# A change to a kernel

A Trainium2 kernel in raw Bass. Each change is traced through the code before it is run; then its result is given, and at the end why.

## The inputs

The reference program's inputs, by name, type and shape:

~~~text
x: float32 [16, 128, 128]
ctx_1024: float32 [16, 128, 128]
L0_attn_Wq: float32 [128, 128]
L0_attn_bq: float32 [128]
L0_attn_Wk: float32 [128, 128]
L0_attn_bk: float32 [128]
L0_attn_Wv: float32 [128, 128]
L0_attn_bv: float32 [128]
L0_attn_Wo: float32 [128, 128]
L0_attn_bo: float32 [128]
L0_xattn_Wq: float32 [128, 128]
L0_xattn_Wk: float32 [128, 128]
L0_xattn_Wv: float32 [128, 128]
L0_xattn_bv: float32 [128]
L0_xattn_Wo: float32 [128, 128]
L0_xattn_bo: float32 [128]
L0_ffn_router_w1: float32 [128, 128]
L0_ffn_router_w2: float32 [128, 16]
L0_ffn_w1: float32 [16, 128, 256]
L0_ffn_w2: float32 [16, 128, 256]
L0_ffn_w3: float32 [16, 256, 128]
~~~

## The kernel

This version passes the check below.

~~~python
import numpy as np
import concourse.bass as bass
from concourse import mybir
from contextlib import ExitStack
B, S, D = 16, 128, 128
H, HD = 16, 8
E, CAP, F = 16, 32, 256
HT = 4
NG = B // HT
MT = F // 128
EPS = 1e-5
SCALE = HD ** -0.5
MASKED = -1e30
RSQRT_MAGIC = 1597463007
NEWTON = 3
LOW_BITS = 12
C_ID, C_IOTA = 0, 128
C_END = C_IOTA + CAP
WQ, WK, WV, WO, XQ, XK, XV, XO, RW1 = range(9)
BV, BO, XBV, XBO = range(4)
def constants():
    c = np.zeros((128, C_END), np.float32)
    c[:, C_ID:C_ID + 128] = np.eye(128)
    p = np.arange(128)
    c[:, C_IOTA:C_IOTA + CAP] = np.arange(1, CAP + 1)
    own = np.zeros((128, HT), np.float32)
    own[p, (p // HD) % HT] = 1.0
    q, k = p[:, None], p[None, :]
    causal = np.where(k <= q, 0.0, MASKED)
    strict = np.where((k < q) | ((q == 0) & (k == 0)), 0.0, MASKED)
    return np.concatenate([c, own], 1), np.stack([np.eye(128), causal, strict], 1).astype(np.float32)
def decoder_kernel(nc, x, ctx_t, consts, masks, weights, bias_cols, bias_rows, rw2, expert_w, scratch, out):
    f32, f32r, bf16, i32 = mybir.dt.float32, mybir.dt.float32r, mybir.dt.bfloat16, mybir.dt.int32
    ALU, ACT, AX = mybir.AluOpType, mybir.ActivationFunctionType, mybir.AxisListType
    ctx = ExitStack()
    with ctx:
        def sb(name, shape, dt=f32):
            return ctx.enter_context(nc.sbuf_tensor(name, shape, dt))
        def ps(name, shape):
            return ctx.enter_context(nc.psum_tensor(name, shape, f32))
        def sem(name):
            return ctx.enter_context(nc.semaphore(name))
        resid = sb("resid", [128, B, 128])
        kv = sb("kv", [128, 4 * B * 128])
        q_parts = kv[:, 0:1024].rearrange("p (s t) -> p s t", s=2)
        k_parts = kv[:, 1024:2048].rearrange("p (s t) -> p s t", s=2)
        ctx_all = kv[:, 2048:4096].rearrange("p (g t) -> p g t", g=NG)
        vt = kv[:, 4096:6144].rearrange("p (b k) -> p b k", b=B)
        late = sb("late", [128, B * 4 * 128])
        q_stack = [sb(f"q_stack{b}", [128, 4, 128]) for b in range(HT)]
        k_stack = late[:, 0:4096].rearrange("p (r g b t) -> p r g b t", r=2, g=4, b=HT)
        work = sb("work", [128, 8192])
        cst = sb("cst", [128, C_END + HT])
        maskf = sb("maskf", [128, 3, 128])
        ident = cst[:, C_ID:C_ID + 128]
        iota = cst[:, C_IOTA:C_IOTA + CAP]
        own = cst[:, C_END:C_END + HT]
        ident_b = sb("ident_b", [128, 128], bf16)
        mask_b = [sb(f"mask_b{i}", [128, HT, 128], bf16) for i in range(2)]
        wt = sb("wt", [128, 9, 128])
        wo_own = [sb(f"wo_own{i}", [128, HT, 128]) for i in range(2)]
        bcol = sb("bcol", [128, 2])
        bq_scaled = sb("bq_scaled", [128, 1])
        brow = sb("brow", [128, 4, 128])
        table_in = sb("table_in", [128, 1])
        table_out = sb("table_out", [128, 6])
        rw2p = sb("rw2p", [128, 32])
        keys_bd = [sb(f"keys_bd{r}", [128, 4, HT, 128], f32r) for r in range(2)]
        values = [sb(f"values{r}", [128, 128]) for r in range(2)]
        probs = [work[:, 4096 + 1024 * u:5120 + 1024 * u].rearrange("p (h k) -> p h k", h=8) for u in (0, 1)]
        probs_t = [work[:, 6144 + 512 * i:6656 + 512 * i] for i in range(4)]
        neg_max = [sb(f"neg_max{u}", [128, 8]) for u in range(2)]
        sums = [sb(f"sums{r}", [128, H]) for r in range(2)]
        rec_small = sb("rec_small", [128, H])
        rec = [sb(f"rec{r}", [128, H, HD]) for r in range(2)]
        rec_t = [sb(f"rec_t{r}", [128, 128]) for r in range(2)]
        heads = [sb(f"heads{r}", [128, HT, 128]) for r in range(2)]
        bn6 = sb("bn6", [128, B, 6])
        mv = sb("mv", [128, B, 2])
        var = sb("var", [128, B])
        rs = sb("rs", [128, B])
        tmp = sb("tmp", [128, B])
        rsi = sb("rsi", [128, B], i32)
        normed4 = sb("normed4", [128, HT, 128])
        normed4_t = sb("normed4_t", [128, HT, 128])
        ctx4 = sb("ctx4", [128, HT, 128])
        lneg = sb("lneg", [128, NG])
        zsum = sb("zsum", [128, NG])
        top = sb("top", [128, NG, CAP])
        tsum = sb("tsum", [128, NG])
        ones = sb("ones", [128, NG, 128])
        def by_group(area, i):
            return area[:, 512 * i:512 * i + 512].rearrange("p (g t) -> p g t", g=NG)
        norm_t = [by_group(kv, g) for g in range(NG)]
        hid = [by_group(kv, NG + g) for g in range(NG)]
        probs_e, left, picked = [by_group(kv, 2 * NG + i) for i in range(3)]
        norm = work[:, 0:2048].rearrange("p (b d) -> p b d", b=B)
        place = [by_group(work, 4 + i) for i in range(2)]
        place_t = [by_group(work, 6 + i) for i in range(2)]
        sel = [sb(f"sel{r}", [128, E, CAP]) for r in range(3)]
        selw = [sb(f"selw{r}", [128, E, CAP]) for r in range(2)]
        scatter = late[:, :].rearrange("p (b m t) -> p b m t", b=B, m=4)
        exp_in = kv[:, :].rearrange("p (e b c) -> p e b c", e=E, b=B)
        exp_out = work[:, :].rearrange("p (b m d) -> p b m d", b=B, m=4)
        exp_out_g = work[:, :].rearrange("p (g b m d) -> p g b m d", g=NG, b=HT, m=4)
        ws = [sb(f"ws{r}", [128, 3 * F]) for r in range(4)]
        w1s = [w[:, 0:F] for w in ws]
        w2s = [w[:, F:2 * F] for w in ws]
        w3s = [w[:, 2 * F:3 * F].rearrange("p (m d) -> p m d", m=MT) for w in ws]
        gate_s = [sb(f"gate_s{m}", [128, 512]) for m in range(MT)]
        act_s = [sb(f"act_s{r}", [128, MT, 512]) for r in range(2)]
        y_s = [sb(f"y_s{r}", [128, NG, 128]) for r in range(2)]
        score_p = ps("score_p", [128, 4, HT, 128])
        turn_p = [ps(f"turn_p{i}", [128, HT, 128]) for i in range(2)]
        heads_p = ps("heads_p", [128, HT, 128])
        aux_p = ps("aux_p", [128, HT, 128])
        banks = [score_p[:, i] for i in range(4)] + [turn_p[0][:], turn_p[1][:], heads_p[:], aux_p[:]]
        s_x = [sem(f"s_x{g}") for g in range(NG)]
        s_const = sem("s_const")
        s_ctx = sem("s_ctx")
        s_ctx4 = sem("s_ctx4")
        s_dve_const = sem("s_dve_const")
        s_pool_const = sem("s_pool_const")
        s_stats = sem("s_stats")
        s_rs = sem("s_rs")
        s_n4 = sem("s_n4")
        s_n4t = sem("s_n4t")
        s_n4c = sem("s_n4c")
        s_qp = sem("s_qp")
        s_kp = sem("s_kp")
        s_vp = sem("s_vp")
        s_qk_out = sem("s_qk_out")
        s_split = sem("s_split")
        s_q_written = sem("s_q_written")
        s_k_written = sem("s_k_written")
        s_q_stack = [sem(f"s_q_stack{b}") for b in range(HT)]
        s_k_stack = sem("s_k_stack")
        s_v_out = sem("s_v_out")
        s_biased = sem("s_biased")
        s_keys = sem("s_keys")
        s_v = sem("s_v")
        s_scored = sem("s_scored")
        s_maxed = sem("s_maxed")
        s_exped = sem("s_exped")
        s_rec = sem("s_rec")
        s_rec_turned = sem("s_rec_turned")
        s_rec_copied = sem("s_rec_copied")
        s_turned = sem("s_turned")
        s_turn_copied = sem("s_turn_copied")
        s_turn3_copied = sem("s_turn3_copied")
        s_mixed = sem("s_mixed")
        s_heads = sem("s_heads")
        s_projected = sem("s_projected")
        s_added = sem("s_added")
        s_norm = sem("s_norm")
        s_norm3 = sem("s_norm3")
        s_norm_t = sem("s_norm_t")
        s_norm_tc = sem("s_norm_tc")
        s_hid = sem("s_hid")
        s_hid_s = sem("s_hid_s")
        s_logits = sem("s_logits")
        s_lmax = sem("s_lmax")
        s_lexp = sem("s_lexp")
        s_place = sem("s_place")
        s_place_t = sem("s_place_t")
        s_place_c = sem("s_place_c")
        s_sel = sem("s_sel")
        s_selw = sem("s_selw")
        s_gathered = sem("s_gathered")
        s_gat_copied = sem("s_gat_copied")
        s_scat = sem("s_scat")
        s_scat_copied = sem("s_scat_copied")
        s_w = [sem(f"s_w{r}") for r in range(4)]
        s_gate = sem("s_gate")
        s_value = sem("s_value")
        s_silu = sem("s_silu")
        s_act = sem("s_act")
        s_y = sem("s_y")
        s_yc = sem("s_yc")
        s_yd = [sem(f"s_yd{r}") for r in range(2)]
        s_comb = sem("s_comb")
        s_fin = sem("s_fin")
        s_out = sem("s_out")
        COMBINE_BANKS = (6, 7, 0, 1, 2, 3, 4, 5)
        turn_bank = (None, banks[1], banks[2], banks[4])
        hidden_bank = (banks[3], banks[1], banks[2], banks[5])
        logit_bank = (banks[0], banks[0], banks[0], banks[6])
        STACKED = 16 * 4
        CONSTS = 16 * 6
        block = ctx.enter_context(nc.Block())
        JOBS = 2 * B
        PREPS = JOBS // HT
        def at_least(n, least):
            return not isinstance(n, int) or n >= least
        def steps(engine, step, slot):
            step(0)
            with engine.Fori(1, 3) as k:
                step(k, SELF)
            step(3)
            step(4)
            with engine.Fori(5, 7) as k:
                step(k, CROSS)
            step(7)
            slot(JOBS, 0, PREPS)
            slot(JOBS + 1, 1, PREPS)
        SELF, CROSS = 0, 1
        KEYS, QUERIES, VALUES, TURN = range(4)
        def kind_of(n, kind):
            return kind if not isinstance(n, int) else SELF if n < B else CROSS
        def has_next(k):
            return not isinstance(k, int) or k < PREPS - 1
        def next_kind(k, kind):
            return kind if not isinstance(k, int) else SELF if k + 1 < NG else CROSS
        def batches_of(q, kind):
            return (q if kind == SELF else q - NG) * HT
        def batches_ahead(k, kind):
            return (k + 2) % NG * HT if isinstance(k, int) else ((2 if kind == SELF else 6) - k) * (B - HT)
        def parity(k, kind):
            return k % 2 if isinstance(k, int) else k * -1 + (2 if kind == SELF else 6)
        def next_parity(k, kind):
            return (k + 1) % 2 if isinstance(k, int) else k - (1 if kind == SELF else 5)
        def newton(vector, engine, cols):
            v, y, w = var[:, cols], rs[:, cols], tmp[:, cols]
            for i in range(NEWTON):
                if i > 0:
                    engine.drain()
                vector.tensor_tensor(w, y, y, ALU.mult)
                engine.drain()
                vector.tensor_tensor(w, w, v, ALU.mult)
                engine.drain()
                vector.tensor_scalar(w, w, -0.5, 1.5, ALU.mult, ALU.add)
                engine.drain()
                last = vector.tensor_tensor(y, y, w, ALU.mult)
            return last
        @block.sync
        def _(sp):
            for g in range(NG):
                sp.dma_start(resid[:, HT * g:HT * g + HT, :],
                             x[HT * g:HT * g + HT].rearrange("b s d -> s b d")).then_inc(s_x[g], 16)
                if g == 0:
                    sp.dma_start(cst[:], consts).then_inc(s_const, 16)
                    sp.dma_start(wt[:], weights).then_inc(s_const, 16)
                    sp.dma_start(maskf[:], masks).then_inc(s_const, 16)
                    sp.dma_start(bcol[:], bias_cols).then_inc(s_const, 16)
                    sp.dma_start(brow[:], bias_rows).then_inc(s_const, 16)
            sp.wait_ge(s_pool_const, 1)
            sp.dma_start(rw2p[:, 0:E], rw2).then_inc(s_const, 16)
            sp.dma_start(ctx_all, ctx_t).then_inc(s_ctx, 16)
            def write_parts(q, i):
                sp.wait_ge(s_split, q * 2 + i + 1)
                sp.dma_start(scratch[i], (k_parts, q_parts)[i]).then_inc((s_k_written, s_q_written)[i], 16)
            def stack_keys(q, r):
                if at_least(q, 2):
                    sp.wait_ge(s_keys, q * 4 - 4)
                sp.wait_ge(s_k_written, q * 16 + 16)
                for s in range(4):
                    sp.dma_start(k_stack[32 * s:32 * s + 32, r].rearrange("p g b t -> p g (b t)"),
                                 scratch[KEYS, :, (0, 1, 0, 1)[s], :].rearrange("(g p) t -> p g t", g=4)).then_inc(s_k_stack, 16)
            def stack_queries(q):
                sp.wait_ge(s_q_written, q * 16 + 16)
                for b in range(HT):
                    if at_least(q, 1):
                        sp.wait_ge(s_scored, (q * 4 + b) * 2 - 6)
                    for s in range(4):
                        sp.dma_start(q_stack[b][32 * s:32 * s + 32],
                                     scratch[QUERIES, :, (0, 0, 1, 1)[s], 128 * b:128 * b + 128]
                                     .rearrange("(g p) t -> p g t", g=4)).then_inc(s_q_stack[b], 16)
            def stack(q, r):
                write_parts(q, KEYS)
                stack_keys(q, r)
                write_parts(q, QUERIES)
                stack_queries(q)
            write_parts(0, KEYS)
            write_parts(0, QUERIES)
            stack_keys(0, 0)
            stack_queries(0)
            stack(1, 1)
            with sp.Fori(1, PREPS // 2) as q2:
                for r in range(2):
                    stack(q2 * 2 + r, r)
            def load(e, e4):
                sp.dma_start(ws[e4][:], expert_w[e]).then_inc(s_w[e4], 16)
            def spread(m, e4):
                sp.wait_ge(s_yc, m * 4 + e4 + 1)
                for b4 in range(HT):
                    dst = exp_out_g[CAP * e4:CAP * e4 + CAP, :, b4, m, :]
                    sp.dma_start(dst, y_s[e4 % 2][CAP * b4:CAP * b4 + CAP, :, :]).then_inc(s_yd[e4 % 2], 16)
            for e4 in range(4):
                load(e4, e4)
            with sp.Fori(0, E // 4 - 1) as m:
                for e4 in range(4):
                    sp.wait_ge(s_y, m * 4 + e4 + 1)
                    load(m * 4 + e4 + 4, e4)
                    spread(m, e4)
            for e4 in range(4):
                spread(E // 4 - 1, e4)
            for g in range(NG):
                sp.wait_ge(s_fin, NG + g + 1)
                sp.dma_start(out[HT * g:HT * g + HT].rearrange("b s d -> s b d"),
                             resid[:, HT * g:HT * g + HT, :]).then_inc(s_out, 16)
            sp.wait_ge(s_out, 16 * NG)
        @block.tensor
        def _(pe):
            pe.wait_ge(s_const, CONSTS)
            def piece(q, i, kind, bank):
                wq, wk, wv = (WQ, WK, WV) if kind == SELF else (XQ, XK, XV)
                source = normed4_t if kind == SELF else ctx4
                if i == TURN:
                    pe.wait_ge(s_n4, q + 1)
                    for b in range(HT):
                        last = nc.tensor.transpose(bank[:, b, :], normed4[:, b, :], ident)
                    last.then_inc(s_n4t, 1)
                elif i == QUERIES:
                    pe.wait_ge(s_n4c, q + 1)
                    nc.tensor.matmul(bank, wt[:, wq, :], normed4_t[:], start=True, stop=True).then_inc(s_qp, 1)
                elif i == KEYS:
                    if kind == CROSS:
                        pe.wait_ge(s_ctx4, q - NG + 1)
                    else:
                        pe.wait_ge(s_n4c, q + 1)
                    nc.tensor.matmul(bank, wt[:, wk, :], source[:], start=True, stop=True).then_inc(s_kp, 1)
                else:
                    for b in range(HT):
                        last = nc.tensor.matmul(bank[:, b, :], source[:, b, :], wt[:, wv, :], start=True, stop=True)
                    last.then_inc(s_vp, 1)
            for i, which in enumerate((TURN, KEYS, QUERIES, VALUES)):
                piece(0, which, SELF, banks[i])
            piece(1, TURN, SELF, aux_p[:])
            pe.wait_ge(s_dve_const, 1)
            def score(n, b, u, kind):
                if at_least(n, 1):
                    pe.wait_ge(s_exped, n * 2 + u - 1)
                elif u == 0:
                    pe.wait_ge(s_qk_out, 2)
                    pe.wait_ge(s_v_out, 1)
                if u == 0:
                    pe.wait_ge(s_keys, n + 1)
                    pe.wait_ge(s_q_stack[b], (n - b) * 16 + 64)
                for i in (2 * u, 2 * u + 1):
                    nc.tensor.matmul(score_p[:, i], ident_b[:], mask_b[kind][:], start=True, stop=False)
                    last = nc.tensor.matmul(score_p[:, i], q_stack[b][:, i, :].bitcast(f32r), keys_bd[b % 2][:, i, :, :],
                                            start=False, stop=True)
                last.then_inc(s_scored, 1)
            def turn(n, g):
                if g % 2 == 0:
                    pe.wait_ge(s_exped, n * 2 + g // 2 + 1)
                if g >= 2:
                    pe.wait_ge(s_turn_copied, n * 3 + g - 1)
                elif at_least(n, 1):
                    pe.wait_ge((s_turn_copied, s_turn3_copied)[g], (n * 3, n)[g])
                for j in range(HT):
                    last = nc.tensor.transpose(turn_p[g % 2][:, j, :], probs[g // 2][:, HT * (g % 2) + j, :], ident)
                last.then_inc(s_turned, 1)
            def mix(n, r, g):
                if g == 0:
                    pe.wait_ge(s_v, n + 1)
                    if at_least(n, 1):
                        pe.wait_ge(s_added, n)
                if g < 3:
                    pe.wait_ge(s_turn_copied, n * 3 + g + 1)
                else:
                    pe.wait_ge(s_turn3_copied, n + 1)
                rows = slice(32 * g, 32 * g + 32)
                last = nc.tensor.matmul(heads_p[rows], values[r][:, rows], probs_t[g], start=True, stop=True)
                if g == 3:
                    last.then_inc(s_mixed, 1)
            def turn_rec(n, r, b, k):
                pe.wait_ge(s_rec, n + 1)
                if b == 0 and not (isinstance(k, int) and k == PREPS):
                    pe.wait_ge(s_n4c, k + 2)
                elif not has_next(k):
                    pe.wait_ge(s_rec_copied, n)
                elif b == VALUES + 1:
                    pe.wait_ge(s_v_out, k + 2)
                else:
                    pe.wait_ge(s_qk_out, k * 2 + 2 + b)
                nc.tensor.transpose(aux_p[:, 0, :], rec[r][:].rearrange("p h i -> p (h i)"), ident).then_inc(s_rec_turned, 1)
            def project(n, r, kind):
                pe.wait_ge(s_heads, n + 1)
                for j in range(HT):
                    last = nc.tensor.matmul(heads_p[:, 0, :], heads[r][:, j, :], wo_own[kind][:, j, :],
                                            start=(j == 0), stop=(j == HT - 1))
                last.then_inc(s_projected, 1)
            def slot(n, b, k, kind=None):
                r = b % 2
                has, has1, has2 = not isinstance(n, int) or n < JOBS, at_least(n, 1) and (not isinstance(n, int) or n <= JOBS), at_least(n, 2)
                if has:
                    score(n, b, 0, kind_of(n, kind))
                if has2:
                    project(n - 2, r, kind_of(n - 2 if isinstance(n, int) else n, kind))
                if has1:
                    turn(n - 1, 0)
                    turn(n - 1, 1)
                    turn_rec(n - 1, 1 - r, b, k)
                if has:
                    score(n, b, 1, kind_of(n, kind))
                if has1:
                    mix(n - 1, 1 - r, 0)
                    mix(n - 1, 1 - r, 1)
                    turn(n - 1, 2)
                    turn(n - 1, 3)
                if has_next(k) and has:
                    if has1:
                        pe.wait_ge(s_rec_copied, n)
                    piece(k + 2 if b == TURN else k + 1, b, next_kind(k, kind), aux_p[:])
                if has1:
                    mix(n - 1, 1 - r, 2)
                    mix(n - 1, 1 - r, 3)
            def step(k, kind=None):
                for b in range(HT):
                    slot(k * HT + b, b, k, kind)
            steps(pe, step, slot)
            def turn_tokens(g):
                pe.wait_ge(*((s_norm, g) if g < NG - 1 else (s_norm3, 1)))
                for b in range(HT):
                    last = nc.tensor.transpose(turn_bank[g][:, b, :], norm[:, HT * g + b, :], ident)
                last.then_inc(s_norm_t, 1)
            def hidden(g):
                if g > 0:
                    pe.wait_ge(s_norm_tc, g)
                nc.tensor.matmul(hidden_bank[g], wt[:, RW1, :], (norm_t[g] if g else normed4_t[:]), start=True, stop=True).then_inc(s_hid, 1)
            def logits(g):
                pe.wait_ge(s_hid_s, g + 1)
                for b in range(HT):
                    last = nc.tensor.matmul(logit_bank[g][32 * b:32 * b + 32, g, :], rw2p[:], hid[g][:, b, :],
                                            start=True, stop=True)
                last.then_inc(s_logits, 1)
            pe.wait_ge(s_exped, JOBS * 2)
            hidden(0)
            for g in range(1, NG - 1):
                turn_tokens(g)
            for g in range(1, NG - 1):
                hidden(g)
            for g in range(NG - 1):
                logits(g)
            turn_tokens(NG - 1)
            hidden(NG - 1)
            logits(NG - 1)
            for i in range(2):
                pe.wait_ge(s_place, i + 1)
                for g in range(NG):
                    last = nc.tensor.transpose(banks[1 + i][:, g, :], place[i][:, g, :], ident)
                last.then_inc(s_place_t, 1)
            def gather(b):
                pe.wait_ge(s_sel, b + 1)
                if b >= 2:
                    pe.wait_ge(s_gat_copied, b - 1)
                nc.tensor.matmul(banks[4 + b % 2], norm[:, b, :], sel[b % 3][:], start=True, stop=True).then_inc(s_gathered, 1)
            pe.wait_ge(s_norm, 3)
            gather(0)
            for b in range(B):
                if b < B - 1:
                    gather(b + 1)
                pe.wait_ge(s_selw, b + 1)
                if b >= 2:
                    pe.wait_ge(s_scat_copied, b - 1)
                for m in range(4):
                    last = nc.tensor.transpose(banks[6 + b % 2][:, m, :], selw[b % 2][:, 4 * m:4 * m + 4, :], ident)
                last.then_inc(s_scat, 1)
            def gate_value(e, e4):
                pe.wait_ge(s_w[e4], (e - e4) * 4 + 16)
                for m in range(MT):
                    if not (isinstance(e, int) and e == 0):
                        pe.wait_ge(s_act, e * MT + m - 1)
                    cols = slice(128 * m, 128 * m + 128)
                    nc.tensor.matmul(banks[m], w1s[e4][:, cols], exp_in[:, e], start=True, stop=True).then_inc(s_gate, 1)
                    nc.tensor.matmul(banks[2 + m], w2s[e4][:, cols], exp_in[:, e], start=True, stop=True).then_inc(s_value, 1)
            def outputs(e, e4):
                r = e4 % 2
                pe.wait_ge(s_act, e * MT + MT)
                if not (isinstance(e, int) and e < 2):
                    pe.wait_ge(s_yc, e - 1)
                for g in range(NG):
                    for m in range(MT):
                        last = nc.tensor.matmul(banks[4 + r][:, g, :], act_s[r][:, m, 128 * g:128 * g + 128],
                                                w3s[e4][:, m, :], start=(m == 0), stop=(m == MT - 1))
                last.then_inc(s_y, 1)
            pe.wait_ge(s_gat_copied, B)
            gate_value(0, 0)
            for e4 in range(3):
                gate_value(e4 + 1, e4 + 1)
                outputs(e4, e4)
            with pe.Fori(1, E // 4) as m4:
                for e4 in range(4):
                    gate_value(m4 * 4 + e4, e4)
                    outputs(m4 * 4 + e4 - 1, (e4 + 3) % 4)
            outputs(E - 1, 3)
            def combine(g, bank, ms):
                for b in range(HT):
                    for m in ms:
                        last = nc.tensor.matmul(banks[bank][:, b, :], scatter[:, HT * g + b, m, :], exp_out[:, HT * g + b, m, :],
                                                start=(m == ms[0]), stop=(m == ms[-1]))
                last.then_inc(s_comb, 1)
            pe.wait_ge(s_act, E * MT)
            for r in range(2):
                pe.wait_ge(s_yd[r], 16 * HT * 6)
            pe.wait_ge(s_scat_copied, B)
            for g in range(NG):
                combine(g, COMBINE_BANKS[g], (0, 1, 2))
            for r in range(2):
                pe.wait_ge(s_yd[r], 16 * HT * 8)
            for g in range(NG):
                combine(g, COMBINE_BANKS[NG + g], (3,))
        @block.scalar
        def _(act):
            def load_table(i, function):
                nc.scalar.activation(table_out[:, i:i + 1], table_in[:], function)
            act.wait_ge(s_pool_const, 1)
            load_table(0, ACT.Exp)
            act.wait_ge(s_const, CONSTS)
            def piece(q, i, kind, bank):
                if i == TURN:
                    act.wait_ge(s_n4t, q + 1)
                    if at_least(q, 1):
                        act.wait_ge(s_qp, q)
                        act.wait_ge(s_vp, q)
                    nc.scalar.copy(normed4_t[:], bank).then_inc(s_n4c, 1)
                elif i in (QUERIES, KEYS):
                    done, stacked = ((s_kp, [s_k_stack]), (s_qp, s_q_stack))[i]
                    act.wait_ge(done, q + 1)
                    if at_least(q, 1):
                        for stack in stacked:
                            act.wait_ge(stack, q * STACKED)
                    to, bank = (k_parts, q_parts)[i][:, 1, :], bank.rearrange("p b t -> p (b t)")
                    if kind == SELF:
                        last = nc.scalar.activation(to, bank, ACT.Identity, bias=(bcol[:, 1:2], bq_scaled[:])[i],
                                                    scale=(1.0, SCALE)[i])
                    else:
                        last = nc.scalar.activation(to, bank, ACT.Copy, scale=(1.0, SCALE)[i])
                    last.then_inc(s_qk_out, 1)
            piece(0, TURN, SELF, banks[0])
            act.wait_ge(s_dve_const, 1)
            piece(0, KEYS, SELF, banks[1])
            piece(0, QUERIES, SELF, banks[2])
            piece(1, TURN, SELF, aux_p[:])
            def exps(n, r, u):
                act.wait_ge(s_maxed, n * 2 + u + 1)
                if at_least(n, 1):
                    act.wait_ge(s_turned, n * 4 + 2 * u - 2)
                if at_least(n, 2) and u == 0:
                    act.wait_ge(s_rec, n - 1)
                for h in range(8):
                    last = nc.scalar.activation(probs[u][:, h, :], score_p[:, 2 * u + h // HT, h % HT, :], ACT.Exp,
                                                bias=neg_max[u][:, h:h + 1], accum_out=sums[r][:, 8 * u + h:8 * u + h + 1])
                last.then_inc(s_exped, 1)
            def slot(n, b, k, kind=None):
                has = not isinstance(n, int) or n < JOBS
                has1 = at_least(n, 1) and (not isinstance(n, int) or n <= JOBS)
                if has:
                    exps(n, b % 2, 0)
                if at_least(n, 1) and (not isinstance(n, int) or n <= JOBS):
                    act.wait_ge(s_rec_turned, n)
                    if at_least(n, 3):
                        act.wait_ge(s_heads, n - 2)
                    nc.scalar.copy(rec_t[1 - b % 2][:], aux_p[:, 0, :]).then_inc(s_rec_copied, 1)
                if has1:
                    act.wait_ge(s_turned, n * 4)
                    nc.scalar.copy(probs_t[3], turn_p[1][:].rearrange("p a b -> p (a b)")).then_inc(s_turn3_copied, 1)
                if has:
                    exps(n, b % 2, 1)
                    if has_next(k) and b != VALUES:
                        piece(k + 2 if b == TURN else k + 1, b, next_kind(k, kind), aux_p[:])
            def step(k, kind=None):
                for b in range(HT):
                    slot(k * HT + b, b, k, kind)
            steps(act, step, slot)
            def copy_tokens(g):
                act.wait_ge(s_norm_t, g)
                nc.scalar.copy(norm_t[g], turn_bank[g]).then_inc(s_norm_tc, 1)
            def silu_hidden(g):
                act.wait_ge(s_hid, g + 1)
                nc.scalar.activation(hid[g], hidden_bank[g], ACT.Silu).then_inc(s_hid_s, 1)
            def exp_logits(g):
                act.wait_ge(s_lmax, 1 if g < NG - 1 else 2)
                nc.scalar.activation(probs_e[:, g, :], logit_bank[g][:, g, :], ACT.Exp, bias=lneg[:, g:g + 1],
                                     accum_out=zsum[:, g:g + 1]).then_inc(s_lexp, 1)
            load_table(1, ACT.Silu)
            for g in range(1, NG - 1):
                copy_tokens(g)
            for g in range(NG - 1):
                silu_hidden(g)
            load_table(2, ACT.Exp)
            for g in range(NG - 1):
                exp_logits(g)
            load_table(4, ACT.Silu)
            copy_tokens(NG - 1)
            silu_hidden(NG - 1)
            load_table(5, ACT.Exp)
            exp_logits(NG - 1)
            load_table(3, ACT.Silu)
            act.wait_ge(s_place_t, 2)
            nc.scalar.copy(place_t[1], banks[2]).then_inc(s_place_c, 1)
            with act.Fori(0, B // 2) as b2:
                for r in range(2):
                    act.wait_ge(s_gathered, b2 * 2 + r + 1)
                    nc.scalar.copy(exp_in[:, :, b2 * 2 + r, :],
                                   banks[4 + r].rearrange("p a b -> p (a b)").rearrange("p (e c) -> p e c", e=E)
                                   ).then_inc(s_gat_copied, 1)
            def silu(e):
                for m in range(MT):
                    act.wait_ge(s_gate, e * MT + m + 1)
                    if not (isinstance(e, int) and e == 0):
                        act.wait_ge(s_act, e * MT + m - 1)
                    nc.scalar.activation(gate_s[m][:], banks[m], ACT.Silu).then_inc(s_silu, 1)
            def copy_out(e, e4):
                act.wait_ge(s_y, e + 1)
                if not (isinstance(e, int) and e < 2):
                    act.wait_ge(s_yd[e4 % 2], (e - e4) * 8 * HT + 16 * HT * (e4 // 2))
                nc.scalar.copy(y_s[e4 % 2][:], banks[4 + e4 % 2]).then_inc(s_yc, 1)
            silu(0)
            for e4 in range(3):
                silu(e4 + 1)
                copy_out(e4, e4)
            with act.Fori(1, E // 4) as m4:
                for e4 in range(4):
                    silu(m4 * 4 + e4)
                    if e4 == 0:
                        act.wait_ge(s_y, m4 * 4)
                        act.wait_ge(s_yd[1], m4 * 32 * HT - 16 * HT)
                        nc.scalar.copy(y_s[1][:], banks[5]).then_inc(s_yc, 1)
                    else:
                        copy_out(m4 * 4 + e4 - 1, e4 - 1)
            copy_out(E - 1, 3)
        @block.gpsimd
        def _(pool):
            nc.gpsimd.memset(table_in[:], 0.0)
            nc.gpsimd.memset(rw2p[:], 0.0).then_inc(s_pool_const, 1)
            nc.gpsimd.memset(ones[:, :, 1:128], 1.0)
            nc.gpsimd.memset(ones[:, :, 0:1], 0.0).then_inc(s_pool_const, 1)
            def add_bias(q, kind):
                pool.wait_ge(s_n4, q + 1)
                group = resid[:, bass.ds(batches_of(q, kind), HT), :]
                row = brow[:, BO if kind == SELF else XBO, :].unsqueeze(1).broadcast_to([128, HT, 128])
                nc.gpsimd.tensor_tensor(group, group, row, ALU.add).then_inc(s_biased, 1)
            def fetch_keys(n, r, b, stacked, ring):
                pool.wait_ge(s_k_stack, stacked * STACKED)
                if at_least(n, 2):
                    pool.wait_ge(s_scored, n * 2 - 2)
                nc.gpsimd.tensor_tensor(keys_bd[r][:], k_stack[:, ring, :, b, :].unsqueeze(2).broadcast_to([128, 4, HT, 128]),
                                        own.unsqueeze(1).unsqueeze(3).broadcast_to([128, 4, HT, 128]), ALU.mult
                                        ).then_inc(s_keys, 1)
            def fetch_values(n, r, kind, k):
                pool.wait_ge(s_v_out, k + 1)
                if at_least(n, 2):
                    pool.wait_ge(s_mixed, n - 1)
                nc.gpsimd.tensor_copy(values[r][:], vt[:, n if kind == SELF else n - B, :]).then_inc(s_v, 1)
            pool.wait_ge(s_const, CONSTS)
            fetch_keys(0, 0, 0, 1, 0)
            add_bias(0, SELF)
            def step(k, kind=None):
                for b in range(HT):
                    n = k * HT + b
                    fetch_values(n, b % 2, kind_of(n, kind), k)
                    if b == 0 and has_next(k) and next_kind(k, kind) == CROSS:
                        group = ctx_all[:, bass.ds(k + 1 - NG, 1), :]
                        pool.wait_ge(s_ctx, 16)
                        nc.gpsimd.tensor_copy(ctx4[:].rearrange("p b t -> p (b t)").unsqueeze(1), group).then_inc(s_ctx4, 1)
                    if b < 3:
                        fetch_keys(n + 1, (b + 1) % 2, b + 1, k + 1, parity(k, kind))
                    elif has_next(k):
                        fetch_keys(n + 1, 0, 0, k + 2, next_parity(k, kind))
                    if b == 3 and not has_next(k):
                        pool.wait_ge(s_stats, k + 1)
                        newton(nc.gpsimd, pool, slice(0, 3 * HT)).then_inc(s_rs, 1)
                        pool.wait_ge(s_rs, PREPS)
                        for g in (1, 2, 0):
                            for i in range(HT * g, HT * g + HT):
                                last = nc.gpsimd.tensor_scalar(norm[:, i, :], resid[:, i, :], mv[:, i, 0:1], rs[:, i:i + 1],
                                                               ALU.subtract, ALU.mult)
                            last.then_inc(s_norm, 1)
                    if b == 1 and has_next(k):
                        pool.wait_ge(s_stats, k + 1)
                        newton(nc.gpsimd, pool, slice(0, HT)).then_inc(s_rs, 1)
                    if b == 3 and has_next(k):
                        add_bias(k + 1, next_kind(k, kind))
            def no_slot(n, b, k):
                pass
            steps(pool, step, no_slot)
            pool.wait_ge(s_place_c, 1)
            for b in range(B):
                pool.wait_ge(s_sel, b + 1)
                if b >= 2:
                    pool.wait_ge(s_scat, b - 1)
                weight = place_t[1][:, b // HT, 32 * (b % HT):32 * (b % HT) + E]
                nc.gpsimd.tensor_tensor(selw[b % 2][:], sel[b % 3][:], weight.unsqueeze(2).broadcast_to([128, E, CAP]),
                                        ALU.mult).then_inc(s_selw, 1)
        @block.vector
        def _(dve):
            def stats(first, col):
                for i in range(HT):
                    nc.vector.bn_stats(bn6[:, col + i, :], resid[:, first + i, :])
                dve.drain()
                for i in range(HT):
                    nc.vector.bn_aggr(mv[:, col + i, :], bn6[:, col + i, :])
            def first_guess(cols):
                v, i = var[:, cols], rsi[:, cols]
                dve.drain()
                nc.vector.tensor_scalar(v, mv[:, cols, 1], EPS, None, ALU.add)
                dve.drain()
                nc.vector.tensor_scalar(i, v.bitcast(i32), 1, None, ALU.logical_shift_right)
                dve.drain()
                return nc.vector.tensor_scalar(rs[:, cols].bitcast(i32), i, -1.0, float(RSQRT_MAGIC), ALU.mult, ALU.add)
            def rsqrt(cols):
                first_guess(cols)
                dve.drain()
                newton(nc.vector, dve, cols)
                dve.drain()
            def normalise(first, col, target=None, count=0):
                if not (isinstance(count, int) and count == 0):
                    dve.wait_ge(s_n4t, count)
                for b in range(HT):
                    last = nc.vector.tensor_scalar((normed4 if target is None else target)[:, b, :], resid[:, first + b, :], mv[:, bass.ds(col + b, 1), 0],
                                                   rs[:, bass.ds(col + b, 1)], ALU.subtract, ALU.mult)
                return last
            dve.wait_ge(s_x[0], 16)
            stats(0, 0)
            rsqrt(slice(0, HT))
            normalise(0, 0).then_inc(s_n4, 1)
            dve.wait_ge(s_const, CONSTS)
            nc.vector.tensor_copy(ident_b[:], maskf[:, 0, :])
            for i in range(2):
                nc.vector.tensor_copy(mask_b[i][:], maskf[:, 1 + i, :].unsqueeze(1).broadcast_to([128, HT, 128]))
            for i, w in enumerate((WO, XO)):
                last = nc.vector.tensor_tensor(wo_own[i][:], wt[:, w, :].unsqueeze(1).broadcast_to([128, HT, 128]),
                                               own.unsqueeze(2).broadcast_to([128, HT, 128]), ALU.mult)
            nc.vector.tensor_scalar(bq_scaled[:], bcol[:, 0:1], SCALE, None, ALU.mult).then_inc(s_dve_const, 1)
            def values_out(q, kind, bank):
                dve.wait_ge(s_vp, q + 1)
                row = brow[:, BV if kind == SELF else XBV, :].unsqueeze(1).broadcast_to([128, HT, 128])
                nc.vector.tensor_tensor(vt[:, bass.ds(batches_of(q, kind), HT), :], bank, row, ALU.add).then_inc(s_v_out, 1)
            def split(q, i):
                parts = (k_parts, q_parts)[i]
                dve.wait_ge(s_qk_out, q * 2 + i + 1)
                high, low = parts[:, 0, :], parts[:, 1, :]
                nc.vector.tensor_scalar(high.bitcast(i32), low.bitcast(i32), LOW_BITS, LOW_BITS,
                                        ALU.logical_shift_right, ALU.logical_shift_left)
                dve.drain()
                nc.vector.tensor_tensor(low, low, high, ALU.subtract).then_inc(s_split, 1)
            split(0, KEYS)
            split(0, QUERIES)
            values_out(0, SELF, banks[3])
            for g in range(1, NG):
                dve.wait_ge(s_x[g], 16)
            stats(HT, 0)
            rsqrt(slice(0, HT))
            normalise(HT, 0, count=1).then_inc(s_n4, 1)
            def maximum(n, u):
                dve.wait_ge(s_scored, n * 2 + u + 1)
                nc.vector.tensor_reduce(neg_max[u][:], score_p[:, 2 * u:2 * u + 2].rearrange("p a h k -> p (a h) k"),
                                        AX.X, ALU.max, negate=True).then_inc(s_maxed, 1)
            def copy_turned(n, g):
                dve.wait_ge(s_turned, n * 4 + g + 1)
                nc.vector.tensor_copy(probs_t[g], turn_p[g % 2][:].rearrange("p a b -> p (a b)")).then_inc(s_turn_copied, 1)
            def slot(n, b, k, kind=None):
                r = b % 2
                has, has1, has2 = not isinstance(n, int) or n < JOBS, at_least(n, 1) and (not isinstance(n, int) or n <= JOBS), at_least(n, 2)
                ahead = has and has_next(k)
                if has:
                    maximum(n, 0)
                if has1:
                    dve.wait_ge(s_exped, n * 2)
                    nc.vector.reciprocal(rec_small[:], sums[1 - r][:])
                    dve.drain()
                    if at_least(n, 3):
                        dve.wait_ge(s_rec_turned, n - 2)
                    nc.vector.tensor_copy(rec[1 - r][:], rec_small[:].unsqueeze(2).broadcast_to([128, H, HD])).then_inc(s_rec, 1)
                if has2:
                    batch = n - 2 if kind_of(n - 2 if isinstance(n, int) else n, kind) == SELF else n - 2 - B
                    if b == 2:
                        dve.wait_ge(s_biased, k + 1)
                    dve.wait_ge(s_projected, n - 1)
                    nc.vector.tensor_tensor(resid[:, batch, :], heads_p[:, 0, :], resid[:, batch, :], ALU.add).then_inc(s_added, 1)
                if ahead and b in (QUERIES + 1, KEYS + 1):
                    split(k + 1, b - 1)
                if has1:
                    copy_turned(n - 1, 0)
                    copy_turned(n - 1, 1)
                if has:
                    maximum(n, 1)
                if has1:
                    copy_turned(n - 1, 2)
                if ahead and b == VALUES:
                    values_out(k + 1, next_kind(k, kind), aux_p[:])
                if has1:
                    dve.wait_ge(s_rec_copied, n)
                    dve.wait_ge(s_mixed, n)
                    nc.vector.tensor_tensor(heads[1 - r][:], heads_p[:], rec_t[1 - r][:].unsqueeze(1).broadcast_to([128, HT, 128]),
                                            ALU.mult).then_inc(s_heads, 1)
                if ahead and b == 0:
                    stats(batches_ahead(k, kind), 0)
                    first_guess(slice(0, HT)).then_inc(s_stats, 1)
                if ahead and b == 2:
                    dve.wait_ge(s_rs, k + 1)
                    normalise(batches_ahead(k, kind), 0, count=k + 2).then_inc(s_n4, 1)
                if has and not has_next(k) and b < 3:
                    stats(b * HT, b * HT)
                    if b == 2:
                        first_guess(slice(0, 3 * HT)).then_inc(s_stats, 1)
            def step(k, kind=None):
                for b in range(HT):
                    slot(k * HT + b, b, k, kind)
            steps(dve, step, slot)
            dve.wait_ge(s_added, JOBS)
            stats(B - HT, B - HT)
            rsqrt(slice(B - HT, B))
            normalise(B - HT, B - HT, norm[:, B - HT:B]).then_inc(s_norm3, 1)
            def largest(groups):
                dve.wait_ge(s_logits, groups[-1] + 1)
                nc.vector.tensor_reduce(lneg[:, groups[0]:groups[-1] + 1], logit_bank[groups[0]][:, groups[0]:groups[-1] + 1, :],
                                        AX.X, ALU.max, negate=True).then_inc(s_lmax, 1)
                for i in range(CAP // 8):
                    source = probs_e if i == 0 else left
                    for g in groups:
                        if i == 0:
                            dve.wait_ge(s_lexp, g + 1)
                        nc.vector.max(top[:, g, 8 * i:8 * i + 8], source[:, g, :])
                    dve.drain()
                    for g in groups:
                        nc.vector.match_replace(left[:, g, :], top[:, g, 8 * i:8 * i + 8], source[:, g, :], -1.0)
                    dve.drain()
            largest(range(NG - 1))
            largest(range(NG - 1, NG))
            nc.vector.tensor_scalar(picked, left, 0.0, None, ALU.is_lt)
            nc.vector.reduce_sum(tsum[:], top[:], AX.X)
            dve.drain()
            dve.wait_ge(s_pool_const, 2)
            nc.vector.tensor_tensor_scan(left.rearrange("p g t -> p (g t)"), ones[:].rearrange("p g t -> p (g t)"),
                                         picked.rearrange("p g t -> p (g t)"), 0.0, ALU.mult, ALU.add)
            nc.vector.scalar_tensor_tensor(tsum[:], zsum[:], 1e-9, tsum[:], ALU.mult, ALU.add)
            dve.drain()
            nc.vector.tensor_tensor(place[0], left, picked, ALU.mult).then_inc(s_place, 1)
            nc.vector.reciprocal(tsum[:], tsum[:])
            dve.drain()
            for g in range(NG):
                last = nc.vector.scalar_tensor_tensor(place[1][:, g, :], probs_e[:, g, :], tsum[:, g:g + 1],
                                                      picked[:, g, :], ALU.mult, ALU.mult)
            last.then_inc(s_place, 1)
            dve.wait_ge(s_place_t, 1)
            nc.vector.tensor_copy(place_t[0], banks[1])
            dve.drain()
            def select(b):
                if b >= 3:
                    dve.wait_ge(s_selw, b - 2)
                    dve.wait_ge(s_gathered, b - 2)
                slots = place_t[0][:, b // HT, 32 * (b % HT):32 * (b % HT) + E]
                nc.vector.tensor_tensor(sel[b % 3][:], slots.unsqueeze(2).broadcast_to([128, E, CAP]),
                                        iota.unsqueeze(1).broadcast_to([128, E, CAP]), ALU.is_equal).then_inc(s_sel, 1)
            select(0)
            select(1)
            for b in range(B):
                if b < B - 2:
                    select(b + 2)
                dve.wait_ge(s_scat, b + 1)
                nc.vector.tensor_copy(scatter[:, b, :, :], banks[6 + b % 2]).then_inc(s_scat_copied, 1)
            def activate(e, r):
                for m in range(MT):
                    dve.wait_ge(s_silu, e * MT + m + 1)
                    dve.wait_ge(s_value, e * MT + m + 1)
                    if not (isinstance(e, int) and e < 2):
                        dve.wait_ge(s_y, e - 1)
                    nc.vector.tensor_tensor(act_s[r][:, m, :], gate_s[m][:], banks[2 + m].rearrange("p a b -> p (a b)"),
                                            ALU.mult).then_inc(s_act, 1)
            activate(0, 0)
            activate(1, 1)
            with dve.Fori(1, E // 2) as e2:
                for r in range(2):
                    activate(e2 * 2 + r, r)
            for i in range(2 * NG):
                dve.wait_ge(s_comb, i + 1)
                if i >= NG:
                    dve.wait_ge(s_fin, i - NG + 1)
                tokens = resid[:, HT * (i % NG):HT * (i % NG) + HT, :]
                nc.vector.tensor_tensor(tokens, banks[COMBINE_BANKS[i]], tokens, ALU.add).then_inc(s_fin, 1)
def kernel(x, ctx_1024, L0_attn_Wq, L0_attn_bq, L0_attn_Wk, L0_attn_bk, L0_attn_Wv, L0_attn_bv, L0_attn_Wo, L0_attn_bo,
           L0_xattn_Wq, L0_xattn_Wk, L0_xattn_Wv, L0_xattn_bv, L0_xattn_Wo, L0_xattn_bo,
           L0_ffn_router_w1, L0_ffn_router_w2, L0_ffn_w1, L0_ffn_w2, L0_ffn_w3):
    import concourse.bacc as bacc
    from concourse.bass_utils import run_bass_kernel_spmd
    consts, masks = constants()
    square = [L0_attn_Wq, L0_attn_Wk, L0_attn_Wv, L0_attn_Wo, L0_xattn_Wq, L0_xattn_Wk, L0_xattn_Wv, L0_xattn_Wo]
    weights = np.stack([np.asarray(w).T for w in square] + [np.asarray(L0_ffn_router_w1)], 1)
    rows = np.stack([np.asarray(r) for r in (L0_attn_bv, L0_attn_bo, L0_xattn_bv, L0_xattn_bo)])
    w3 = np.asarray(L0_ffn_w3).reshape(E, MT, 128, D).transpose(0, 2, 1, 3).reshape(E, 128, MT * D)
    expert_w = np.concatenate([np.asarray(L0_ffn_w1), np.asarray(L0_ffn_w2), w3], 2)
    arrays = {
        "x": np.asarray(x),
        "ctx_t": np.asarray(ctx_1024).reshape(NG, HT * S, D).transpose(2, 0, 1),
        "consts": consts,
        "masks": masks,
        "weights": weights,
        "bias_cols": np.stack([np.asarray(L0_attn_bq), np.asarray(L0_attn_bk)], 1),
        "bias_rows": np.broadcast_to(rows, (128, 4, 128)),
        "rw2": np.asarray(L0_ffn_router_w2),
        "expert_w": expert_w,
    }
    arrays = {k: np.ascontiguousarray(v) for k, v in arrays.items()}
    nc = bacc.Bacc("TRN2", target_bir_lowering=False, num_devices=1)
    aps = {k: nc.dram_tensor(k, v.shape, mybir.dt.from_np(v.dtype), kind="ExternalInput").ap() for k, v in arrays.items()}
    out = nc.dram_tensor("out", (B, S, D), mybir.dt.float32, kind="ExternalOutput").ap()
    scratch = nc.dram_tensor("scratch", (2, 128, 2, HT * S), mybir.dt.float32, kind="Internal").ap()
    decoder_kernel(nc, **aps, scratch=scratch, out=out)
    return run_bass_kernel_spmd(nc, [arrays], core_ids=[0]).results[0]["out"]
~~~

## The check

Each version is built for the chip and then run in the instruction-level simulator with its race detector on. The run must end, and the outputs must be finite and agree with the reference within bounds. A version can fail by a data race, a semaphore race, a deadlock, NaN or inf, wrong values, a read of memory that it has not written, or a refusal by the build. The simulator fills memory that was never written with NaN and refuses most reads of bytes that still belong to an earlier tile.

## Change 1, to the kernel above

~~~diff
--- before.py
+++ after.py
@@ -668,7 +668,7 @@
                                 last = nc.gpsimd.tensor_scalar(norm[:, i, :], resid[:, i, :], mv[:, i, 0:1], rs[:, i:i + 1],
                                                                ALU.subtract, ALU.mult)
                             last.then_inc(s_norm, 1)
-                    if b == 1 and has_next(k):
+                    if b == 2 and has_next(k):
                         pool.wait_ge(s_stats, k + 1)
                         newton(nc.gpsimd, pool, slice(0, HT)).then_inc(s_rs, 1)
                     if b == 3 and has_next(k):
@@ -781,17 +781,18 @@
                     copy_turned(n - 1, 2)
                 if ahead and b == VALUES:
                     values_out(k + 1, next_kind(k, kind), aux_p[:])
+                if ahead and b == 0:
+                    stats(batches_ahead(k, kind), 0)
+                if ahead and b == 1:
+                    first_guess(slice(0, HT)).then_inc(s_stats, 1)
+                if ahead and b == 3:
+                    dve.wait_ge(s_rs, k + 1)
+                    normalise(batches_ahead(k, kind), 0, count=k + 2).then_inc(s_n4, 1)
                 if has1:
                     dve.wait_ge(s_rec_copied, n)
                     dve.wait_ge(s_mixed, n)
                     nc.vector.tensor_tensor(heads[1 - r][:], heads_p[:], rec_t[1 - r][:].unsqueeze(1).broadcast_to([128, HT, 128]),
                                             ALU.mult).then_inc(s_heads, 1)
-                if ahead and b == 0:
-                    stats(batches_ahead(k, kind), 0)
-                    first_guess(slice(0, HT)).then_inc(s_stats, 1)
-                if ahead and b == 2:
-                    dve.wait_ge(s_rs, k + 1)
-                    normalise(batches_ahead(k, kind), 0, count=k + 2).then_inc(s_n4, 1)
                 if has and not has_next(k) and b < 3:
                     stats(b * HT, b * HT)
                     if b == 2:
~~~

### Trace

1. Hunk by hunk.
   - Pool: the `newton(nc.gpsimd, pool, slice(0, HT))` block moves from `b == 1` to `b == 2`. It touches `var`, `rs`, `tmp`, `s_stats`, `s_rs`.
   - DVE: `stats` stays in slot b=0 but goes before the `heads` product. It touches `bn6`, `mv`, `resid`.
   - DVE: `first_guess` and its `s_stats` increment move to b=1, before `heads`. They touch `var`, `rsi`, `rs`.
   - DVE: `normalise` moves from b=2 after `heads` to b=3 before it. It touches `normed4`, `s_rs`, `s_n4t`, `s_n4`.
   - The old blocks go, and no wait is lost with them.

2. Does `s_n4` in slot 3 deadlock with PE? Two increments precede the loop, so step k raises it to k+3. PE in slot 4k+3 runs `piece(k + 2, TURN)`, waiting for `s_n4` >= k+3, and only then mixes 2 and 3. DVE's `dve.wait_ge(s_mixed, n)` needs mix 3. Had `normalise` stayed after `heads`, this would be a cycle. The new block stands ahead of that wait. DVE first needs `copy_turned(n - 1, 2)`, and PE issues `turn(n - 1, 2)` before the piece. k=0: `s_n4` reaches 3 in slot 3 and PE wants 3. k=3: 6 and 6. k=6: 9 and 9. No cycle.

3. Can the new waits be met? `normalise` waits for `s_n4t` >= k+2. PE supplied turns 0 and 1 before the loop, and step k-1 supplies k+2. It also waits for `s_rs` >= k+1, given by Pool at b=2. Pool first passes `fetch_values(4k+2)`, needing `s_mixed` >= 4k+1, and `fetch_keys(4k+3)`, needing `s_scored` >= 8k+4. Both are met by the end of PE slot 4k+1. Its `s_stats` >= k+1 comes from DVE slot 4k+1 ahead of that slot's `heads` waits. DVE there needs keys 4k+1, fetched by Pool at b=0. Pool's b=3 work follows, and DVE slot 4k+3 needs none of it: keys 4k+3 are fetched before Newton. All close.

4. ACT and the next step. ACT's TURN piece in slot 4k+3 waits for `s_n4t` >= k+3 after both `exps`. PE's TURN piece needs `s_rec_copied` >= n, copied by ACT before `exps(n, ., 1)`. The next `turn_rec` at b=0 wants `s_n4c` >= k'+2 = k+3, given by that ACT piece. Closed.

5. Is `mv` or `rs` read too early? `first_guess` begins with `dve.drain()`, so the slot-0 `bn_aggr` writes have finished. The drain matters, as the Trainium skill says same-engine order alone does not make a read-after-write safe on VectorE. Nothing between slots 0 and 3 overwrites `mv`. The next `stats` is in slot 4k+4, after drains, and the next `first_guess` is in slot 4k+5, after DVE passed `s_rs` >= k+1. Pool Newton therefore cannot still be using `var` or `rs`. Step 7 writes `var[0:12]` in slot 30, also after `s_rs` >= 7.

6. `normed4`: `s_n4t` >= k+2 means group k+1 has been transposed before the overwrite, and PE reads only after `s_n4`. Closed.

7. `resid`: is group (k+2)%4 stable from slot 0 to slot 3? DVE adds batches 4k-2 to 4k+1, modulo 16, so groups k-1 and k. Pool at b=3 runs `add_bias(k + 1)`, another group. `add_bias(k + 2)` occurs in step k+1 and waits for `s_n4` >= k+3, this very normalisation. For k=2, group 0 must hold all self output: jobs 0 to 3 are added in slots 2 to 5, before slot 8. For k=6, jobs 16 to 19 are added in slots 18 to 21, before slot 24. `dve.wait_ge(s_biased, k + 1)` at b=2 needs the bias issued in step k-1, which waits for `s_n4` >= k+1 from step k-2. No cycle.

8. Counts at the end: `s_stats` gets 7 from steps 0 to 6 and 1 from step 7, matching Pool's 8. `s_rs` likewise reaches 8 for `wait_ge(s_rs, PREPS)`. Inside `Fori`, `k` is symbolic, `has_next` is true and `b` is a Python integer, so each block is emitted once. `batches_ahead` gives 12 at k=1, 0 at k=2, 12 at k=5 and 0 at k=6, as before. Operands and engines are unchanged.

9. Every wait has a supplier and every moved access an order. The riskiest is the `s_n4` production in slot 3 against PE's TURN wait, closed by its place before `dve.wait_ge(s_mixed, n)`. The arithmetic is unchanged, so the forecast is a pass.

Verdict before the run: it passes the check (chance of passing: 94 in 100).

### Result

The version passed the check.

## Why change 1 passed

A near version deadlocked:

~~~text
DeadlockException: Deadlock detected!
simulate(): machine quiescent with 22 timeline(s) still parked — deadlock:
  Core 0: DVE waits for PE, PE waits for DVE.
  The program has branches, so an instruction said to be still to come may never run.
  Core 0: DVE is stuck at I-4314 (TensorTensor, kernel.py:791): s_mixed (Sem139) is 2 and must be >= 3. PE I-658 (Matmult, kernel.py:364) would add 1, but comes 5 instructions after I-651, where PE is stuck; 21 more instructions would add to it.
[cut]
~~~

From that version to this one:

~~~diff
--- before.py
+++ after.py
@@ -786,4 +786,7 @@
                 if ahead and b == 1:
                     first_guess(slice(0, HT)).then_inc(s_stats, 1)
+                if ahead and b == 3:
+                    dve.wait_ge(s_rs, k + 1)
+                    normalise(batches_ahead(k, kind), 0, count=k + 2).then_inc(s_n4, 1)
                 if has1:
                     dve.wait_ge(s_rec_copied, n)
@@ -791,7 +794,4 @@
                     nc.vector.tensor_tensor(heads[1 - r][:], heads_p[:], rec_t[1 - r][:].unsqueeze(1).broadcast_to([128, HT, 128]),
                                             ALU.mult).then_inc(s_heads, 1)
-                if ahead and b == 3:
-                    dve.wait_ge(s_rs, k + 1)
-                    normalise(batches_ahead(k, kind), 0, count=k + 2).then_inc(s_n4, 1)
                 if has and not has_next(k) and b < 3:
                     stats(b * HT, b * HT)
~~~

The easiest place to break was DVE's third publication of `normed4`, in slot 3. In that slot PE runs `piece(k + 2, TURN)`, which waits on `s_n4`, before `mix(n - 1, 1 - r, 2)` and `mix(n - 1, 1 - r, 3)`. Only the last mix raises `s_mixed`. The rule, from the code, is that DVE's `normalise(...).then_inc(s_n4, 1)` must stand before its `dve.wait_ge(s_mixed, n)` in the slot where PE needs it. The new `b == 3` block does.

The near version had that block after the `heads` product. Its message shows DVE stuck with `s_mixed` at 2, needing 3: this is n=3. The incrementing I-658 lies five instructions beyond I-651, where PE is stuck. The message does not name PE's semaphore; it is likely `s_n4`, at 2 before the first loop publication and needed at 3. The two versions differ only in that block's place.

The moved block's own inputs also arrive. Pool runs Newton at `b == 2` after `fetch_keys` for job 4k+3, and `s_stats` comes from slot 4k+1 before that slot's `heads` waits. `s_n4t` >= k+2 is supplied by the preceding step, or at k=0 by PE's two TURN pieces before the loop. The old kernel had the block after the product but at `b == 2`, one slot before PE's TURN wait, and that slot protected it.

The trace in hindsight. Step 2 decided it. It predicted the near version's cycle ("Had `normalise` stayed after `heads`, this would be a cycle") and closed it by the block's place. Recounting gives `s_n4` 3 at k=0, 6 at k=3 and 9 at k=6, equal to PE's needs. The later counts also hold: `s_scored` 8k+4 after slot 4k+1, and eight increments each for `s_stats` and `s_rs`. The pass settles the open doubts about supply and ordering in the simulator; the chip was not run. No step rested on left-out lines.

To carry over. When a produced value moves to a later slot of a software pipeline, check that its increment still stands before any wait on the consumer engine's work that the consumer issues only after waiting for that value.
